# A change to a kernel

A Trainium2 kernel in raw Bass. Each change is traced through the code before it is run; then its result is given, and at the end why.

## The inputs

From the reference program:

~~~python
kernel_name = 'mk_seq_postln_d1_jaxref_r8_237d5a'
~~~

The reference program's inputs, by name, type and shape:

~~~text
L0_attn_x: float32 [2, 1024, 512]
L0_attn_wq: float32 [512, 512]
L0_attn_wk: float32 [512, 512]
L0_attn_wv: float32 [512, 512]
L0_attn_wo: float32 [512, 512]
L0_ffn_ln_w: float32 [512]
L0_ffn_gate_w: float32 [1792, 512]
L0_ffn_up_w: float32 [1792, 512]
L0_ffn_down_w: float32 [512, 1792]
~~~

## The kernel

This version passes the check below. Parts that the changes do not touch are left out, as marked.

~~~python
from contextlib import ExitStack
import concourse.bass as bass
from concourse import mybir
F32 = mybir.dt.float32
F32R = mybir.dt.float32r
ALU = mybir.AluOpType
ACT = mybir.ActivationFunctionType
AX = mybir.AxisListType
P = 128
BATCH, SEQ, DIM = 2, 1024, 512
TOK = BATCH * SEQ
HEADS = 32
HD = DIM // HEADS
HALF = HD // 2
INNER = 1792
KT = DIM // P
IT = INNER // P
BLK = 512
NBLK = TOK // BLK
ST = BLK // P
QB = SEQ // P
SCALE = float(HD) ** -0.5
EPS = 1e-5
MASKED = -1e30
LEAST = -3e38
STEPS = HEADS // 2 * BATCH
SLOTS = 4
PARTS = 4 * HD
MROW = P - 2
def chunks(n):
    return [(c, min(512, n - c)) for c in range(0, n, 512)]
MAX_UNITS = [(qb, h, c, w) for qb in reversed(range(QB)) for c, w in reversed(chunks((qb + 1) * P))
             for h in range(2)]
UNITS = len(MAX_UNITS)
ST_PAIRS = [(kb, c, max(c * BLK, kb * P), (c + 1) * BLK - max(c * BLK, kb * P))
            for kb in range(QB) for c in range(kb * P // BLK, SEQ // BLK)]
PAIRS_STEP = len(ST_PAIRS)
assert UNITS == 2 * PAIRS_STEP
MAX_BANKS, ST_RING, P_RING = 3, 2, 6
PV_LAG = 2
assert UNITS % MAX_BANKS == 0 and PAIRS_STEP % ST_RING == 0 and PAIRS_STEP % P_RING == 0
def pairs_of(kb):
    return [p for p in range(PAIRS_STEP) if ST_PAIRS[p][0] == kb]
def at_least(engine, sem, value):
    if not isinstance(value, int) or value > 0:
        engine.wait_ge(sem, value)
# ... lines 47 to 52 left out
class Place:
    def __init__(self, nc, start):
        self.nc, self.at = nc, start
    def __call__(self, name, shape, dt=F32):
        size = 4
        for n in shape[1:]:
            size *= n
        tensor = self.nc.alloc_sbuf_tensor_at(name, shape, dt, offset=self.at)
        self.at += (size + 31) // 32 * 32
        return tensor
def layer_kernel(nc, x, xT, wqT, wkT, wvT, woT, ln_w, gateT, upT, downT, cos, sin, out):
    ctx = ExitStack()
    with ctx:
        def sem(name):
            return ctx.enter_context(nc.semaphore(name))
        qk_dram = nc.dram_tensor("qk_parts", (2, HEADS, 2, HD, TOK), F32, kind="Internal").ap()
        o_dram = nc.dram_tensor("attn_raw", (HEADS, 2 * HD, TOK), F32, kind="Internal").ap()
        BASE = 16 * 1024 + 256
        fixed = Place(nc, BASE)
        ident = fixed("ident", [P, P])
        lnw_sb = fixed("lnw_sb", [P, KT])
        mhalf = fixed("mhalf", [P, ST])
        stats = fixed("stats", [P, 2, ST, 6])
        mv1 = fixed("mv1", [P, ST, 2])
        mv2 = fixed("mv2", [P, ST, 2])
        var_eps = fixed("var_eps", [P, ST])
        rstd1 = fixed("rstd1", [P, ST])
        ms_eps = fixed("ms_eps", [P, ST])
        rms = fixed("rms", [P, ST])
        var_eps2 = fixed("var_eps2", [P, ST])
        rstd2 = fixed("rstd2", [P, ST])
        o_sb = [fixed(f"o_sb{r}", [P, BLK]) for r in range(2)]
        recip = [fixed(f"recip{r}", [P, BLK]) for r in range(2)]
        TOP = 224 * 1024 - 64
        V_AT = TOP - TOK // P * DIM * 4
        v_sb = Place(nc, V_AT)("v_sb", [P, TOK // P, DIM])
        a = Place(nc, fixed.at)
        w_raw = [a(f"w_raw{n}", [P, KT, DIM]) for n in range(3)]
        x_raw = [a(f"x_raw{j}", [P, KT, BLK]) for j in range(2)]
        w_hi = [a(f"w_hi{n}", [P, KT, DIM], F32R) for n in range(3)]
        w_lo = [a(f"w_lo{n}", [P, KT, DIM], F32R) for n in range(3)]
        x_hi = [a(f"x_hi{j}", [P, KT, BLK], F32R) for j in range(2)]
        x_lo = [a(f"x_lo{j}", [P, KT, BLK], F32R) for j in range(2)]
        cos_sb = a("cos_sb", [P, SEQ])
        sin_sb = a("sin_sb", [P, SEQ])
        term = [a(f"term{n}", [P, BLK]) for n in range(4)]
        rot = [a(f"rot{r}", [P, 2, BLK]) for r in range(2)]
        rot_hi = [a(f"rot_hi{r}", [P, 2, BLK], F32R) for r in range(2)]
        rot_lo = [a(f"rot_lo{r}", [P, 2, BLK], F32R) for r in range(2)]
        assert a.at <= V_AT, a.at
        b = Place(nc, fixed.at)
        gate_sb = b("gate_sb", [P, KT, INNER])
        up_sb = b("up_sb", [P, KT, INNER])
        d = Place(nc, b.at)
        q_st, k_st = [], []
        def stacks(s):
            q_st.append(b(f"q_st{s}", [P, 2, SEQ], F32R))
            k_st.append(b(f"k_st{s}", [P, 2, SEQ], F32R))
        for s in range(2):
            stacks(s)
        masked = [b(f"masked{n}", [P, BLK]) for n in range(MAX_BANKS + 1)]
        for s in range(2, SLOTS):
            stacks(s)
        probs = b("probs", [P, P_RING, 2, BLK])
        v_pair = [b(f"v_pair{r}", [P, QB, 2, 2 * HD]) for r in range(2)]
        mask = b("mask", [P, BLK])
        row_max = b("row_max", [P, 2, 2, QB])
        m_parts = b("m_parts", [P, 2, 2, QB], F32R)
        m_turned = [b(f"m_turned{s}", [P, 32]) for s in range(SLOTS)]
        assert b.at <= V_AT, b.at
        wo_hi = d("wo_hi", [P, KT, DIM], F32R)
        wo_lo = d("wo_lo", [P, KT, DIM], F32R)
        attn_hi = d("attn_hi", [P, KT, BLK], F32R)
        attn = Place(nc, d.at)("attn", [P, KT, BLK])
        attn_lo = d("attn_lo", [P, KT, BLK], F32R)
        norm_tok = attn
        wo_raw = d("res1", [P, ST, DIM])
        res = [d("res0", [P, ST, DIM]), wo_raw]
        nx_hi = [d(f"nx_hi{r}", [P, KT, BLK], F32R) for r in range(2)]
        nx_lo = [d(f"nx_lo{r}", [P, KT, BLK], F32R) for r in range(2)]
# ... lines 133 to 135 left out
        u_lo = [d(f"u_lo{r}", [P, KT, P], F32R) for r in range(2)]
        d_hi = [d(f"d_hi{r}", [P, DIM], F32R) for r in range(2)]
        d_lo = [d(f"d_lo{r}", [P, DIM], F32R) for r in range(2)]
        hid = d("hid", [P, BLK])
        h_hi = [d(f"h_hi{r}", [P, BLK], F32R) for r in range(2)]
        h_lo = [d(f"h_lo{r}", [P, BLK], F32R) for r in range(2)]
        DOWN_AT = TOP - IT * DIM * 4
        down_sb = Place(nc, DOWN_AT)("down_sb", [P, IT, DIM])
        assert d.at <= DOWN_AT, d.at
        psum = ctx.enter_context(nc.psum_tensor("psum", [P, 8, BLK], F32))
        bank = [psum[:, n, :] for n in range(8)]
        proj_ps = [bank[0:2], bank[2:4]]
        v_ps = bank[4:6]
# ... lines 149 to 152 left out
        gate_ps, up_ps = bank[4], bank[5]
        c_ps = bank[6:8]
        tables_in = sem("tables_in")
        w_in = [sem(f"w_in{n}") for n in range(3)]
        x_in = [sem(f"x_in{j}") for j in range(2)]
        w_hi_done = sem("w_hi_done")
        w_lo_done = sem("w_lo_done")
        x_hi_done = sem("x_hi_done")
        x_lo_done = sem("x_lo_done")
        proj_done = sem("proj_done")
        proj_free = sem("proj_free")
        term_done = sem("term_done")
        rot_free = sem("rot_free")
        rot_done = sem("rot_done")
        rot_hi_done = sem("rot_hi_done")
        rot_lo_done = sem("rot_lo_done")
        qk_stored = [sem(f"qk_stored{r}") for r in range(2)]
        v_done = sem("v_done")
        v_free = sem("v_free")
        setup_done = sem("setup_done")
        stack_const = sem("stack_const")
# ... lines 174 to 189 left out
        ffn_w_in = sem("ffn_w_in")
# ... lines 191 to 205 left out
        rstd1_done = sem("rstd1_done")
# ... lines 207 to 224 left out
        rstd2_done = sem("rstd2_done")
        out_ready = sem("out_ready")
        out_stored = [sem(f"out_stored{r}") for r in range(2)]
        def plain(ap):
            return ap.bitcast(F32)
        def by_tile(dram):
            return dram.rearrange("(k p) n -> p k n", p=P)
        xT_tiles, x_tiles, out_tiles = by_tile(xT), by_tile(x), by_tile(out)
        PAIRS = [(0, 0), (0, 1), (1, 0)]
        FFN_STEPS = IT
        def ffn_done(n, i):
            return n * FFN_STEPS + i + 1
        block = ctx.enter_context(nc.Block())
        @block.sync
        def _(sp):
            sp.dma_start(w_raw[0][:], by_tile(wqT)).then_inc(w_in[0], 16)
            sp.dma_start(x_raw[0][:], xT_tiles[:, :, 0:BLK]).then_inc(x_in[0], 16)
            sp.dma_start(cos_sb[:], cos.broadcast_to((P, SEQ))).then_inc(tables_in, 16)
            sp.dma_start(sin_sb[:], sin.broadcast_to((P, SEQ))).then_inc(tables_in, 16)
            sp.dma_start(w_raw[1][:], by_tile(wkT)).then_inc(w_in[1], 16)
            sp.dma_start(w_raw[2][:], by_tile(wvT)).then_inc(w_in[2], 16)
            sp.dma_start(x_raw[1][:], xT_tiles[:, :, BLK:2 * BLK]).then_inc(x_in[1], 16)
            sp.dma_start(lnw_sb[:], ln_w).then_inc(tables_in, 16)
            for tb in range(NBLK):
                if 1 <= tb < NBLK - 1:
                    sp.wait_ge(x_lo_done, KT * tb)
                    sp.dma_start(x_raw[(tb + 1) % 2][:], xT_tiles[:, :, (tb + 1) * BLK:(tb + 2) * BLK])\
                        .then_inc(x_in[(tb + 1) % 2], 16)
                for g in range(4):
                    sp.wait_ge(rot_lo_done, 4 * tb + g + 1)
                    heads = slice(g % 2 * 16, g % 2 * 16 + 16)
                    for e in range(2):
                        for part, src in enumerate((rot_hi[g % 2], rot_lo[g % 2])):
                            sp.dma_start(qk_dram[g // 2, heads, part, e * HALF:(e + 1) * HALF,
                                                 tb * BLK:(tb + 1) * BLK],
                                         plain(src[:, e, :])).then_inc(qk_stored[g % 2], 16)
            for r in range(2):
                sp.wait_ge(qk_stored[r], 1 + 16 * 4 * 2 * NBLK)
            def load(t, j):
                at_least(sp, st_scores, (t - SLOTS + 1) * PAIRS_STEP)
                if isinstance(t, int) and t < SLOTS:
                    sp.wait_ge(stack_const, 2 * (t + 1))
                s, cols = j % SLOTS, slice(j % 2 * SEQ, j % 2 * SEQ + SEQ)
                for h in range(2):
                    head = (t - j % SLOTS) + j // 2 % 2 * 2 + h if not isinstance(t, int) else t // 2 * 2 + h
                    for part in range(2):
                        src = qk_dram[0, bass.ds(head, 1), part, :, cols].broadcast_to((2, HD, SEQ))
                        sp.dma_start(plain(q_st[s][part * 2 * HD:(part + 1) * 2 * HD, h, :]), src)\
                            .then_inc(stack_in[s], 16)
                    src = qk_dram[1, bass.ds(head, 1), :, :, cols].rearrange("o a r n -> o (a r) n")
                    sp.dma_start(plain(k_st[s][0:PARTS, h, :]), src.broadcast_to((2, 2 * HD, SEQ)))\
                        .then_inc(stack_in[s], 16)
            def place_maxima(t, j):
                sp.wait_ge(m_turned_done, t + 1)
                rows = plain(q_st[j % SLOTS][MROW:MROW + 2, :, :]).rearrange(
                    "p h (g c x) -> p (h g) c x", c=4, x=32)
                for c in range(4):
                    sp.dma_start(rows[:, :, c, :], m_turned[j % SLOTS][32 * c:32 * c + 32, :])\
                        .then_inc(m_in[j % SLOTS], 16)
            def store_output(t, j):
                r = j % 2
                sp.wait_ge(o_copied, t + 1)
                if isinstance(t, int):
                    head = t // 2 * 2
                else:
                    head = (t - j) + j // 2 * 2
                for c in range(2):
                    first = r * SEQ + c * BLK
                    sp.dma_start(o_dram[bass.ds(head, 2), :, first:first + BLK],
                                 o_sb[r][c * 64:(c + 1) * 64, :]).then_inc(o_stored[r], 16)
            load(0, 0)
            load(1, 1)
            for t in range(SLOTS):
                if t >= 3:
                    store_output(t - 3, t - 3)
                if t == 1:
                    sp.dma_start(gate_sb[:], by_tile(gateT)).then_inc(ffn_w_in, 16)
                    sp.dma_start(up_sb[:], by_tile(upT)).then_inc(ffn_w_in, 16)
                place_maxima(t, t)
                load(t + 2, t + 2)
            with sp.Fori(1, STEPS // SLOTS - 1) as i:
                for j in range(SLOTS):
                    store_output(i * SLOTS + (j - 3), j - 3)
                    place_maxima(i * SLOTS + j, j)
# ... lines 309 to 314 left out
                place_maxima(t, t)
                if t + 2 < STEPS:
                    load(t + 2, t + 2)
            def load_attn(n, k):
                at_least(sp, attn_scaled, n * KT + k - 1)
                if n and k == 0:
                    sp.wait_ge(turned_done, n * KT)
                cols, heads = slice(n * BLK, (n + 1) * BLK), slice(8 * k, 8 * k + 8)
                sp.dma_start(attn[:, k, :], o_dram[heads, 0:HD, cols]).then_inc(attn_in[k % 2], 16)
                sp.dma_start(recip[k % 2][:], o_dram[heads, HD:2 * HD, cols]).then_inc(attn_in[k % 2], 16)
            def load_res(n):
                if n == 1:
# ... lines 327 to 365 left out
        def _(pool):
# ... lines 367 to 369 left out
            pool.sem_inc(qk_stored[0], 1)
            pool.sem_inc(qk_stored[1], 1)
            pool.sem_inc(down_done, 1)
            nc.gpsimd.memset(mhalf[:], -0.5)
            nc.gpsimd.memset(ident[:], 0.0).then_inc(setup_done, 1)
            pool.wait_ge(setup_done, 1)
            nc.gpsimd.affine_select(out=ident[:], in_=ident[:], compare_op=ALU.not_equal, fill=1.0, base=0,
                                    pattern=[[-1, P]], channel_multiplier=1).then_inc(setup_done, 1)
            with pool.Fori(0, NBLK // 2) as n:
                for j in range(2):
                    for g in range(4):
                        use = n * 8 + j * 4 + g
                        pool.wait_ge(rot_hi_done, use + 1)
                        nc.gpsimd.tensor_tensor(rot_lo[g % 2][:], rot[g % 2][:], plain(rot_hi[g % 2][:]),
                                                ALU.subtract).then_inc(rot_lo_done, 1)
                        pool.wait_ge(rot_lo_done, use + 1)
                        pool.sem_inc(rot_free, 1)
            for r in range(2):
                pool.wait_ge(qk_stored[r], 1 + 16 * 4 * 2 * NBLK)
            pool.wait_ge(v_free, 2 + NBLK * ST)
            for s in range(SLOTS):
                nc.gpsimd.memset(plain(q_st[s][PARTS:P, :, :]), 0.0).then_inc(stack_const, 1)
                nc.gpsimd.memset(plain(k_st[s][PARTS:P, :, :]), 1.0).then_inc(stack_const, 1)
            pool.wait_ge(stack_const, 2 * SLOTS)
            for r in range(2):
                nc.gpsimd.memset(v_pair[r][:], 1.0).then_inc(setup_done, 1)
            nc.gpsimd.memset(mask[:], 0.0).then_inc(setup_done, 1)
            pool.wait_ge(setup_done, 5)
            nc.gpsimd.affine_select(out=mask[:, BLK - P:BLK], in_=mask[:, BLK - P:BLK], compare_op=ALU.is_ge,
                                    fill=MASKED, base=0, pattern=[[-1, P]], channel_multiplier=1)\
                .then_inc(setup_done, 1)
            def step(t, j):
                at_least(pool, pv_done, (t - 1) * QB)
                cols = t // 2 * 2 * HD if isinstance(t, int) else (t - j) * HD + j // 2 * 2 * HD
                src = v_sb[:, j % 2 * QB:(j % 2 + 1) * QB, bass.ds(cols, 2 * HD)]
                nc.gpsimd.tensor_copy(v_pair[j % 2][:, :, :, 0:HD],
                                      src.rearrange("p k (h d) -> p k h d", h=2)).then_inc(v_pair_done, 1)
                for kb in range(QB):
                    p = pairs_of(kb)[0]
                    pool.wait_ge(exp_done, t * PAIRS_STEP + p + 1)
                    pool.sem_inc(pool_waited, 1)
                    p2 = probs[:, p % P_RING, :, 0:P]
                    nc.gpsimd.affine_select(out=p2, in_=p2, compare_op=ALU.is_ge, fill=0.0, base=0,
                                            pattern=[[0, 2], [1, P]], channel_multiplier=-1)\
                        .then_inc(causal_done, 1)
            for_steps(pool, step)
            steps = [0]
            def link(ins):
                steps[0] += 1
                ins.then_inc(pool_step, 1)
                pool.wait_ge(pool_step, steps[0])
            def first_norm(n):
                pool.wait_ge(mv1_done, ST * (n + 1))
                if n:
                    pool.wait_ge(norm_tok_done, ST * n)
                mean_var = mv1[:, :, 1]
                link(nc.gpsimd.tensor_scalar(var_eps[:], mean_var, EPS, None, ALU.add))
                link(nc.gpsimd.tensor_tensor(rstd1[:], var_eps[:], mhalf[:], ALU.pow))
                link(nc.gpsimd.tensor_tensor(ms_eps[:], rstd1[:], rstd1[:], ALU.mult))
                link(nc.gpsimd.tensor_tensor(ms_eps[:], ms_eps[:], mean_var, ALU.mult))
                link(nc.gpsimd.tensor_scalar(ms_eps[:], ms_eps[:], EPS, None, ALU.add))
                nc.gpsimd.tensor_tensor(rms[:], ms_eps[:], mhalf[:], ALU.pow).then_inc(rstd1_done, 1)
            def second_norm(n):
                pool.wait_ge(mv2_done, ST * (n + 1))
                if n:
                    pool.wait_ge(out_ready, ST * n)
                link(nc.gpsimd.tensor_scalar(var_eps2[:], mv2[:, :, 1], EPS, None, ALU.add))
                nc.gpsimd.tensor_tensor(rstd2[:], var_eps2[:], mhalf[:], ALU.pow).then_inc(rstd2_done, 1)
            first_norm(0)
            for n in range(NBLK):
                if n >= 1:
# ... lines 441 to 443 left out
            second_norm(NBLK - 1)
        @block.scalar
        def _(act):
            def weight_hi(n):
                act.wait_ge(w_in[n], 16)
                nc.scalar.copy(w_hi[n][:], w_raw[n][:]).then_inc(w_hi_done, 1)
            for n in range(3):
                weight_hi(n)
            with act.Fori(0, NBLK // 2) as n:
                for j in range(2):
                    act.wait_ge(x_in[j], n * 16 + 16)
                    for k in range(KT):
                        nc.scalar.copy(x_hi[j][:, k, :], x_raw[j][:, k, :]).then_inc(x_hi_done, 1)
                    for g in range(4):
                        act.wait_ge(rot_done, n * 8 + j * 4 + g + 1)
                        act.wait_ge(qk_stored[g % 2], n * 256 + j * 128 + g // 2 * 64 + 1)
                        nc.scalar.copy(rot_hi[g % 2][:], rot[g % 2][:]).then_inc(rot_hi_done, 1)
                    for s in range(ST):
                        act.wait_ge(v_done, n * 8 + j * 4 + s + 1)
                        nc.scalar.copy(v_sb[:, bass.ds(n * 8 + j * 4 + s, 1), :].rearrange("p o n -> p (o n)"),
                                       v_ps[s % 2]).then_inc(v_free, 1)
            def exps(t, first, last):
                for p in range(first, last):
                    kb, c, q0, w = ST_PAIRS[p]
                    scores, to = st_ps[p % ST_RING], probs[:, p % P_RING]
                    act.wait_ge(st_scores, t * PAIRS_STEP + p + 1)
                    skip = P if w == P else 0
                    diagonal = q0 == kb * P
# ... lines 472 to 491 left out
            def step(t, j):
                exps(t, 0, PV_LAG)
                if not (isinstance(t, int) and t == 0):
                    output(t, j)
                exps(t, PV_LAG, PAIRS_STEP)
# ... lines 497 to 505 left out
            def turned_parts(n, ks):
                at_least(act, up_done, (n - 1) * FFN_STEPS)
                for k in ks:
                    act.wait_ge(turned_done, n * KT + k + 1)
                    nc.scalar.activation(nx_hi[n % 2][:, k, :], c_ps[k % 2], ACT.Copy,
                                         scale=lnw_sb[:, k:k + 1]).then_inc(nx_hi_done, 1)
# ... lines 512 to 516 left out
            def silu_of(n, i, r):
                act.wait_ge(gate_done, n * FFN_STEPS + i + 1)
                at_least(act, h_lo_done, n * FFN_STEPS + i)
                nc.scalar.activation(hid[:], gate_ps, ACT.Silu).then_inc(silu_done, 1)
                at_least(act, down_done, n * FFN_STEPS + i)
                src = down_sb[:, i, :] if isinstance(i, int) else \
                    down_sb[:, bass.ds(i, 1), :].rearrange("p o n -> p (o n)")
                nc.scalar.copy(d_hi[r][:], src).then_inc(d_hi_done, 1)
            def ffn_step(n, i, r):
                gate_up_hi(n, i, r)
                silu_of(n, i - 1, 1 - r)
            def ffn_steps(n, first, last):
                with act.Fori(first // 2, last // 2) as i:
                    for r in range(2):
                        ffn_step(n, i * 2 + r, r)
            act.wait_ge(ffn_w_in, 32)
            gate_up_hi(0, 0, 0)
            act.wait_ge(down_in, 16)
            turned_parts(0, range(KT))
            for n in range(NBLK):
# ... lines 537 to 544 left out
                with act.Fori(2, 4) as i:
                    for r in range(2):
                        ffn_step(n, i * 2 + r, r)
                        if r == 0:
                            act.wait_ge(c_done, (n + 1) * ST)
                        attn_part(n + 1, i * 2 + (r - 4))
                ffn_steps(n, 8, 10)
# ... lines 552 to 555 left out
            silu_of(NBLK - 1, IT - 1, 1)
        @block.vector
        def _(dve):
            for n in range(3):
                dve.wait_ge(w_hi_done, n + 1)
                nc.vector.tensor_tensor(w_lo[n][:], w_raw[n][:], plain(w_hi[n][:]), ALU.subtract)\
                    .then_inc(w_lo_done, 1)
            dve.wait_ge(tables_in, 48)
            with dve.Fori(0, NBLK // 2) as n:
                for j in range(2):
                    for k in range(KT):
                        dve.wait_ge(x_hi_done, n * 8 + j * 4 + k + 1)
                        nc.vector.tensor_tensor(x_lo[j][:, k, :], x_raw[j][:, k, :], plain(x_hi[j][:, k, :]),
                                                ALU.subtract).then_inc(x_lo_done, 1)
                    cos_j, sin_j = (t[:, j * BLK:(j + 1) * BLK] for t in (cos_sb, sin_sb))
                    for g in range(4):
                        use = n * 8 + j * 4 + g
                        even, odd = proj_ps[g % 2]
                        dve.wait_ge(proj_done, use + 1)
                        nc.vector.tensor_tensor(term[0][:], even, cos_j, ALU.mult)
                        nc.vector.tensor_tensor(term[1][:], odd, sin_j, ALU.mult)
                        nc.vector.tensor_tensor(term[2][:], even, sin_j, ALU.mult)
                        nc.vector.tensor_tensor(term[3][:], odd, cos_j, ALU.mult).then_inc(term_done, 1)
                        dve.wait_ge(term_done, use + 1)
                        dve.sem_inc(proj_free, 1)
                        dve.wait_ge(rot_free, use + 1)
                        nc.vector.tensor_tensor(rot[g % 2][:, 0, :], term[0][:], term[1][:], ALU.subtract)
                        nc.vector.tensor_tensor(rot[g % 2][:, 1, :], term[2][:], term[3][:], ALU.add)\
                            .then_inc(rot_done, 1)
                        dve.wait_ge(rot_done, use + 1)
            dve.wait_ge(setup_done, 6)
            def step(t, j):
                for u, (qb, h, c, w) in enumerate(MAX_UNITS):
                    diagonal = c + w == (qb + 1) * P
                    dve.wait_ge(max_scores, t * UNITS + u + 1)
                    if diagonal:
                        dve.sem_inc(dve_waited, 1)
                    scores = max_ps[u % MAX_BANKS][:, 0:w]
                    to = row_max[:, c // BLK, h, qb:qb + 1]
                    if diagonal:
                        nc.vector.tensor_tensor_reduce(masked[u % (MAX_BANKS + 1)][:, 0:w], scores, mask[:, BLK - w:BLK], 1.0, LEAST,
                                                       ALU.add, ALU.max, to).then_inc(max_taken, 1)
                    else:
                        nc.vector.tensor_reduce(to, scores, AX.X, ALU.max).then_inc(max_taken, 1)
# ... lines 600 to 652 left out
            def first_norm(n):
                dve.wait_ge(rstd1_done, n + 1)
                for s in range(ST):
                    z = res[n % 2][:, s, :]
                    nc.vector.tensor_scalar(z, z, mv1[:, s, 0:1], rstd1[:, s:s + 1], ALU.subtract, ALU.mult)\
                        .then_inc(norm1_done, 1)
                for s in range(ST):
                    dve.wait_ge(norm1_done, n * ST + s + 1)
                    nc.vector.tensor_scalar(norm_tok[:, s, :], res[n % 2][:, s, :], rms[:, s:s + 1], None,
                                            ALU.mult).then_inc(norm_tok_done, 1)
            def turned_parts(n, ks):
                for k in ks:
                    dve.wait_ge(nx_hi_done, n * KT + k + 1)
                    nc.vector.scalar_tensor_tensor(nx_lo[n % 2][:, k, :], c_ps[k % 2], lnw_sb[:, k:k + 1],
                                                   plain(nx_hi[n % 2][:, k, :]), ALU.mult, ALU.subtract)\
                        .then_inc(nx_lo_done, 1)
# ... lines 669 to 704 left out
            def second_norm(n):
                dve.wait_ge(rstd2_done, n + 1)
                for s in range(ST):
                    z = res[n % 2][:, s, :]
                    nc.vector.tensor_scalar(z, z, mv2[:, s, 0:1], rstd2[:, s:s + 1], ALU.subtract, ALU.mult)\
                        .then_inc(out_ready, 1)
            def ffn_step(n, i, r):
                gate_up_lo(n, i, r)
                hidden(n, i - 1, 1 - r)
# ... lines 714 to 717 left out
            dve.wait_ge(wo_in, 16)
            nc.vector.tensor_copy(wo_hi[:], wo_raw[:]).then_inc(wo_hi_done, 1)
            dve.wait_ge(wo_hi_done, 1)
            nc.vector.tensor_tensor(wo_lo[:], wo_raw[:], plain(wo_hi[:]), ALU.subtract).then_inc(wo_lo_done, 1)
            for k in range(KT):
                attn_scale(0, k, k % 2)
                dve.wait_ge(attn_scaled, k + 1)
                nc.vector.tensor_copy(attn_hi[:, k, :], attn[:, k, :]).then_inc(attn_hi_done, 1)
                attn_part(0, k)
            first_sum(0)
            first_norm(0)
            dve.wait_ge(ffn_w_in, 32)
            dve.wait_ge(down_in, 16)
            gate_up_lo(0, 0, 0)
            turned_parts(0, range(KT))
# ... lines 733 to 767 left out
        def _(pe):
# ... lines 769 to 773 left out
            with pe.Fori(0, NBLK // 2) as n:
                for j in range(2):
                    for g in range(4):
                        use = n * 8 + j * 4 + g
                        w = g // 2
                        pe.wait_ge(w_lo_done, w + 1)
                        pe.wait_ge(proj_free, use + 1)
                        for half in range(2):
                            cols = slice((g % 2 * 2 + half) * P, (g % 2 * 2 + half + 1) * P)
                            for k in range(KT):
                                if g == 0 and half == 0:
                                    pe.wait_ge(x_lo_done, n * 8 + j * 4 + k + 1)
                                mm = product(proj_ps[g % 2][half],
                                             (w_hi[w][:, k, cols], w_lo[w][:, k, cols]),
                                             (x_hi[j][:, k, :], x_lo[j][:, k, :]), k == 0, k == KT - 1)
                        mm.then_inc(proj_done, 1)
                    for s in range(ST):
                        pe.wait_ge(w_lo_done, 3)
                        pe.wait_ge(v_free, n * 8 + j * 4 + s + 1)
                        rows = slice(s * P, (s + 1) * P)
                        for k in range(KT):
                            mm = product(v_ps[s % 2], (x_hi[j][:, k, rows], x_lo[j][:, k, rows]),
                                         (w_hi[2][:, k, :], w_lo[2][:, k, :]), k == 0, k == KT - 1)
                        mm.then_inc(v_done, 1)
            pe.wait_ge(rot_done, 4 * NBLK)
            pe.wait_ge(v_free, 2 + NBLK * ST)
            def max_scores_of(t, j, p):
                s = j % SLOTS
# ... lines 802 to 834 left out
            def step(t, j, maxima=True, late=True, last=True):
                fixed_t = isinstance(t, int)
                if maxima:
                    s = j % SLOTS
                    pe.wait_ge(stack_in[s], t // SLOTS * 96 + 96 if fixed_t else (t - j) * 24 + 96)
                s2 = (j - 2) % SLOTS
                if late:
                    uses = (t - 2) // SLOTS * 64 + 64 if fixed_t else (t - j) * 16 + (j - 2) // SLOTS * 64 + 64
                    pe.wait_ge(m_in[s2], uses)
                for p in range(PAIRS_STEP):
                    if late:
                        st_scores_of(t - 2, s2, p)
                    if maxima:
                        max_scores_of(t, j, p)
                    behind = (p - PV_LAG) % PAIRS_STEP
                    kb = ST_PAIRS[behind][0]
                    if pairs_of(kb)[-1] != behind:
                        continue
                    if p >= PV_LAG and late:
                        values(t - 2, s2, kb)
                    elif p < PV_LAG and (not fixed_t or t >= 3):
                        values(t - 3, (j - 3) % SLOTS, kb)
# ... lines 857 to 938 left out
def kernel(L0_attn_x, L0_attn_wq, L0_attn_wk, L0_attn_wv, L0_attn_wo, L0_ffn_ln_w, L0_ffn_gate_w,
# ... lines 940 to 965 left out
    args = {name: nc.dram_tensor(name, a.shape, mybir.dt.from_np(a.dtype), kind="ExternalInput").ap()
            for name, a in arrays.items()}
    out = nc.dram_tensor("out", (TOK, DIM), F32, kind="ExternalOutput").ap()
# ... lines 969 to 972 left out
~~~

## The check

Each version is built for the chip and then run in the instruction-level simulator with its race detector on. The run must end, and the outputs must be finite and agree with the reference within bounds. A version can fail by a data race, a semaphore race, a deadlock, NaN or inf, wrong values, a read of memory that it has not written, or a refusal by the build. The simulator fills memory that was never written with NaN and refuses most reads of bytes that still belong to an earlier tile.

## Change 1, to the kernel above

~~~diff
--- before.py
+++ after.py
@@ -35,7 +35,7 @@
 ST_PAIRS = [(kb, c, max(c * BLK, kb * P), (c + 1) * BLK - max(c * BLK, kb * P))
             for kb in range(QB) for c in range(kb * P // BLK, SEQ // BLK)]
 PAIRS_STEP = len(ST_PAIRS)
-assert UNITS == 2 * PAIRS_STEP
+assert UNITS == 2 * PAIRS_STEP and SLOTS == KT
 MAX_BANKS, ST_RING, P_RING = 3, 2, 6
 PV_LAG = 2
 assert UNITS % MAX_BANKS == 0 and PAIRS_STEP % ST_RING == 0 and PAIRS_STEP % P_RING == 0
@@ -58,7 +58,7 @@
         for n in shape[1:]:
             size *= n
         tensor = self.nc.alloc_sbuf_tensor_at(name, shape, dt, offset=self.at)
-        self.at += (size + 31) // 32 * 32
+        self.at += (size + 15) // 16 * 16
         return tensor
 def layer_kernel(nc, x, xT, wqT, wkT, wvT, woT, ln_w, gateT, upT, downT, cos, sin, out):
     ctx = ExitStack()
@@ -101,31 +101,41 @@
         rot_lo = [a(f"rot_lo{r}", [P, 2, BLK], F32R) for r in range(2)]
         assert a.at <= V_AT, a.at
         b = Place(nc, fixed.at)
-        gate_sb = b("gate_sb", [P, KT, INNER])
-        up_sb = b("up_sb", [P, KT, INNER])
-        d = Place(nc, b.at)
         q_st, k_st = [], []
-        def stacks(s):
-            q_st.append(b(f"q_st{s}", [P, 2, SEQ], F32R))
-            k_st.append(b(f"k_st{s}", [P, 2, SEQ], F32R))
-        for s in range(2):
-            stacks(s)
-        masked = [b(f"masked{n}", [P, BLK]) for n in range(MAX_BANKS + 1)]
-        for s in range(2, SLOTS):
-            stacks(s)
-        probs = b("probs", [P, P_RING, 2, BLK])
+        q_st.append(b("q_st0", [P, 2, SEQ], F32R))
+        k_st.append(b("k_st0", [P, 2, SEQ], F32R))
+        q_st.append(b("q_st1", [P, 2, SEQ], F32R))
+        assert b.at == fixed.at + 3 * KT * DIM * 4
+        SMALL_AT = b.at
+        mask = b("mask", [P, BLK])
         v_pair = [b(f"v_pair{r}", [P, QB, 2, 2 * HD]) for r in range(2)]
-        mask = b("mask", [P, BLK])
         row_max = b("row_max", [P, 2, 2, QB])
         m_parts = b("m_parts", [P, 2, 2, QB], F32R)
         m_turned = [b(f"m_turned{s}", [P, 32]) for s in range(SLOTS)]
+        K1_AT = b.at
+        k_st.append(b("k_st1", [P, 2, SEQ], F32R))
+        assert b.at <= fixed.at + (3 + 2) * KT * DIM * 4
+        gate_sb = b("gate_sb", [P, KT, INNER])
+        up_sb = b("up_sb", [P, KT, INNER])
+        MASKED_AT = b.at
+        masked = [b(f"masked{n}", [P, BLK]) for n in range(MAX_BANKS + 1)]
+        for s in range(2, SLOTS):
+            q_st.append(b(f"q_st{s}", [P, 2, SEQ], F32R))
+            k_st.append(b(f"k_st{s}", [P, 2, SEQ], F32R))
+        probs = b("probs", [P, P_RING, 2, BLK])
         assert b.at <= V_AT, b.at
-        wo_hi = d("wo_hi", [P, KT, DIM], F32R)
-        wo_lo = d("wo_lo", [P, KT, DIM], F32R)
-        attn_hi = d("attn_hi", [P, KT, BLK], F32R)
-        attn = Place(nc, d.at)("attn", [P, KT, BLK])
-        attn_lo = d("attn_lo", [P, KT, BLK], F32R)
+        early = Place(nc, fixed.at)
+        wo_hi = early("wo_hi", [P, KT, DIM], F32R)
+        wo_lo = early("wo_lo", [P, KT, DIM], F32R)
+        attn_hi = early("attn_hi", [P, KT, BLK], F32R)
+        assert early.at <= SMALL_AT
+        h_hi = [early(f"h_hi{r}", [P, BLK], F32R) for r in range(2)]
+        hid = early("hid", [P, BLK])
+        assert early.at <= K1_AT
+        attn = Place(nc, K1_AT)("attn", [P, KT, BLK])
+        attn_lo = Place(nc, K1_AT)("attn_lo", [P, KT, BLK], F32R)
         norm_tok = attn
+        d = Place(nc, MASKED_AT)
         wo_raw = d("res1", [P, ST, DIM])
         res = [d("res0", [P, ST, DIM]), wo_raw]
         nx_hi = [d(f"nx_hi{r}", [P, KT, BLK], F32R) for r in range(2)]
@@ -136,8 +146,6 @@
         u_lo = [d(f"u_lo{r}", [P, KT, P], F32R) for r in range(2)]
         d_hi = [d(f"d_hi{r}", [P, DIM], F32R) for r in range(2)]
         d_lo = [d(f"d_lo{r}", [P, DIM], F32R) for r in range(2)]
-        hid = d("hid", [P, BLK])
-        h_hi = [d(f"h_hi{r}", [P, BLK], F32R) for r in range(2)]
         h_lo = [d(f"h_lo{r}", [P, BLK], F32R) for r in range(2)]
         DOWN_AT = TOP - IT * DIM * 4
         down_sb = Place(nc, DOWN_AT)("down_sb", [P, IT, DIM])
@@ -153,7 +161,8 @@
         gate_ps, up_ps = bank[4], bank[5]
         c_ps = bank[6:8]
         tables_in = sem("tables_in")
-        w_in = [sem(f"w_in{n}") for n in range(3)]
+        first_in = [sem(f"first_in{k}") for k in range(KT)]
+        w_in = [None] + [sem(f"w_in{n}") for n in range(1, 3)]
         x_in = [sem(f"x_in{j}") for j in range(2)]
         w_hi_done = sem("w_hi_done")
         w_lo_done = sem("w_lo_done")
@@ -237,29 +246,18 @@
         block = ctx.enter_context(nc.Block())
         @block.sync
         def _(sp):
-            sp.dma_start(w_raw[0][:], by_tile(wqT)).then_inc(w_in[0], 16)
-            sp.dma_start(x_raw[0][:], xT_tiles[:, :, 0:BLK]).then_inc(x_in[0], 16)
+            for k in range(KT):
+                sp.dma_start(w_raw[0][:, k, :], by_tile(wqT)[:, k, :]).then_inc(first_in[k], 16)
+                sp.dma_start(x_raw[0][:, k, :], xT_tiles[:, k, 0:BLK]).then_inc(first_in[k], 16)
             sp.dma_start(cos_sb[:], cos.broadcast_to((P, SEQ))).then_inc(tables_in, 16)
             sp.dma_start(sin_sb[:], sin.broadcast_to((P, SEQ))).then_inc(tables_in, 16)
             sp.dma_start(w_raw[1][:], by_tile(wkT)).then_inc(w_in[1], 16)
             sp.dma_start(w_raw[2][:], by_tile(wvT)).then_inc(w_in[2], 16)
             sp.dma_start(x_raw[1][:], xT_tiles[:, :, BLK:2 * BLK]).then_inc(x_in[1], 16)
             sp.dma_start(lnw_sb[:], ln_w).then_inc(tables_in, 16)
-            for tb in range(NBLK):
-                if 1 <= tb < NBLK - 1:
-                    sp.wait_ge(x_lo_done, KT * tb)
-                    sp.dma_start(x_raw[(tb + 1) % 2][:], xT_tiles[:, :, (tb + 1) * BLK:(tb + 2) * BLK])\
-                        .then_inc(x_in[(tb + 1) % 2], 16)
-                for g in range(4):
-                    sp.wait_ge(rot_lo_done, 4 * tb + g + 1)
-                    heads = slice(g % 2 * 16, g % 2 * 16 + 16)
-                    for e in range(2):
-                        for part, src in enumerate((rot_hi[g % 2], rot_lo[g % 2])):
-                            sp.dma_start(qk_dram[g // 2, heads, part, e * HALF:(e + 1) * HALF,
-                                                 tb * BLK:(tb + 1) * BLK],
-                                         plain(src[:, e, :])).then_inc(qk_stored[g % 2], 16)
-            for r in range(2):
-                sp.wait_ge(qk_stored[r], 1 + 16 * 4 * 2 * NBLK)
+            def all_stored(blocks):
+                for r in range(2):
+                    sp.wait_ge(qk_stored[r], 1 + 16 * 4 * 2 * blocks)
             def load(t, j):
                 at_least(sp, st_scores, (t - SLOTS + 1) * PAIRS_STEP)
                 if isinstance(t, int) and t < SLOTS:
@@ -292,16 +290,30 @@
                     first = r * SEQ + c * BLK
                     sp.dma_start(o_dram[bass.ds(head, 2), :, first:first + BLK],
                                  o_sb[r][c * 64:(c + 1) * 64, :]).then_inc(o_stored[r], 16)
-            load(0, 0)
+            for tb in range(NBLK):
+                if 1 <= tb < NBLK - 1:
+                    sp.wait_ge(x_lo_done, KT * tb)
+                    sp.dma_start(x_raw[(tb + 1) % 2][:], xT_tiles[:, :, (tb + 1) * BLK:(tb + 2) * BLK])\
+                        .then_inc(x_in[(tb + 1) % 2], 16)
+                for g in range(4):
+                    if tb == 2 and g == 1:
+                        all_stored(2)
+                        load(0, 0)
+                    sp.wait_ge(rot_lo_done, 4 * tb + g + 1)
+                    heads = slice(g % 2 * 16, g % 2 * 16 + 16)
+                    for e in range(2):
+                        for part, src in enumerate((rot_hi[g % 2], rot_lo[g % 2])):
+                            sp.dma_start(qk_dram[g // 2, heads, part, e * HALF:(e + 1) * HALF,
+                                                 tb * BLK:(tb + 1) * BLK],
+                                         plain(src[:, e, :])).then_inc(qk_stored[g % 2], 16)
+            all_stored(NBLK)
             load(1, 1)
             for t in range(SLOTS):
                 if t >= 3:
                     store_output(t - 3, t - 3)
-                if t == 1:
-                    sp.dma_start(gate_sb[:], by_tile(gateT)).then_inc(ffn_w_in, 16)
-                    sp.dma_start(up_sb[:], by_tile(upT)).then_inc(ffn_w_in, 16)
                 place_maxima(t, t)
                 load(t + 2, t + 2)
+                sp.dma_start(gate_sb[:, t, :], by_tile(gateT)[:, t, :]).then_inc(ffn_w_in, 16)
             with sp.Fori(1, STEPS // SLOTS - 1) as i:
                 for j in range(SLOTS):
                     store_output(i * SLOTS + (j - 3), j - 3)
@@ -315,6 +327,8 @@
                 place_maxima(t, t)
                 if t + 2 < STEPS:
                     load(t + 2, t + 2)
+                k = t - (STEPS - SLOTS)
+                sp.dma_start(up_sb[:, k, :], by_tile(upT)[:, k, :]).then_inc(ffn_w_in, 16)
             def load_attn(n, k):
                 at_least(sp, attn_scaled, n * KT + k - 1)
                 if n and k == 0:
@@ -375,6 +389,12 @@
             pool.wait_ge(setup_done, 1)
             nc.gpsimd.affine_select(out=ident[:], in_=ident[:], compare_op=ALU.not_equal, fill=1.0, base=0,
                                     pattern=[[-1, P]], channel_multiplier=1).then_inc(setup_done, 1)
+            def stack_constants(stacks):
+                for stack in stacks:
+                    nc.gpsimd.memset(plain(stack[PARTS:P, :, :]), 0.0 if stack in q_st else 1.0)\
+                        .then_inc(stack_const, 1)
+            pool.wait_ge(w_lo_done, KT + 2)
+            stack_constants([q_st[0], k_st[0], q_st[1]])
             with pool.Fori(0, NBLK // 2) as n:
                 for j in range(2):
                     for g in range(4):
@@ -384,20 +404,21 @@
                                                 ALU.subtract).then_inc(rot_lo_done, 1)
                         pool.wait_ge(rot_lo_done, use + 1)
                         pool.sem_inc(rot_free, 1)
+            pool.wait_ge(x_lo_done, KT * NBLK)
+            pool.wait_ge(stack_const, 3)
+            nc.gpsimd.memset(mask[:], 0.0).then_inc(setup_done, 1)
+            stack_constants([k_st[1]])
+            pool.wait_ge(setup_done, 3)
+            nc.gpsimd.affine_select(out=mask[:, BLK - P:BLK], in_=mask[:, BLK - P:BLK], compare_op=ALU.is_ge,
+                                    fill=MASKED, base=0, pattern=[[-1, P]], channel_multiplier=1)\
+                .then_inc(setup_done, 1)
+            for r in range(2):
+                nc.gpsimd.memset(v_pair[r][:], 1.0).then_inc(setup_done, 1)
             for r in range(2):
                 pool.wait_ge(qk_stored[r], 1 + 16 * 4 * 2 * NBLK)
             pool.wait_ge(v_free, 2 + NBLK * ST)
-            for s in range(SLOTS):
-                nc.gpsimd.memset(plain(q_st[s][PARTS:P, :, :]), 0.0).then_inc(stack_const, 1)
-                nc.gpsimd.memset(plain(k_st[s][PARTS:P, :, :]), 1.0).then_inc(stack_const, 1)
-            pool.wait_ge(stack_const, 2 * SLOTS)
-            for r in range(2):
-                nc.gpsimd.memset(v_pair[r][:], 1.0).then_inc(setup_done, 1)
-            nc.gpsimd.memset(mask[:], 0.0).then_inc(setup_done, 1)
-            pool.wait_ge(setup_done, 5)
-            nc.gpsimd.affine_select(out=mask[:, BLK - P:BLK], in_=mask[:, BLK - P:BLK], compare_op=ALU.is_ge,
-                                    fill=MASKED, base=0, pattern=[[-1, P]], channel_multiplier=1)\
-                .then_inc(setup_done, 1)
+            stack_constants([q_st[2], k_st[2], q_st[3], k_st[3]])
+            pool.wait_ge(setup_done, 6)
             def step(t, j):
                 at_least(pool, pv_done, (t - 1) * QB)
                 cols = t // 2 * 2 * HD if isinstance(t, int) else (t - j) * HD + j // 2 * 2 * HD
@@ -444,24 +465,28 @@
             second_norm(NBLK - 1)
         @block.scalar
         def _(act):
-            def weight_hi(n):
+            def x_hi_of(tb):
+                if tb:
+                    act.wait_ge(x_in[tb % 2], (tb + 1) // 2 * 16)
+                for k in range(KT):
+                    nc.scalar.copy(x_hi[tb % 2][:, k, :], x_raw[tb % 2][:, k, :]).then_inc(x_hi_done, 1)
+            for k in range(KT):
+                act.wait_ge(first_in[k], 32)
+                nc.scalar.copy(w_hi[0][:, k, :], w_raw[0][:, k, :]).then_inc(w_hi_done, 1)
+                nc.scalar.copy(x_hi[0][:, k, :], x_raw[0][:, k, :]).then_inc(x_hi_done, 1)
+            for n in range(1, 3):
                 act.wait_ge(w_in[n], 16)
                 nc.scalar.copy(w_hi[n][:], w_raw[n][:]).then_inc(w_hi_done, 1)
-            for n in range(3):
-                weight_hi(n)
-            with act.Fori(0, NBLK // 2) as n:
-                for j in range(2):
-                    act.wait_ge(x_in[j], n * 16 + 16)
-                    for k in range(KT):
-                        nc.scalar.copy(x_hi[j][:, k, :], x_raw[j][:, k, :]).then_inc(x_hi_done, 1)
-                    for g in range(4):
-                        act.wait_ge(rot_done, n * 8 + j * 4 + g + 1)
-                        act.wait_ge(qk_stored[g % 2], n * 256 + j * 128 + g // 2 * 64 + 1)
-                        nc.scalar.copy(rot_hi[g % 2][:], rot[g % 2][:]).then_inc(rot_hi_done, 1)
-                    for s in range(ST):
-                        act.wait_ge(v_done, n * 8 + j * 4 + s + 1)
-                        nc.scalar.copy(v_sb[:, bass.ds(n * 8 + j * 4 + s, 1), :].rearrange("p o n -> p (o n)"),
-                                       v_ps[s % 2]).then_inc(v_free, 1)
+            for tb in range(NBLK):
+                for g in range(4):
+                    act.wait_ge(rot_done, tb * 4 + g + 1)
+                    act.wait_ge(qk_stored[g % 2], tb * 128 + g // 2 * 64 + 1)
+                    nc.scalar.copy(rot_hi[g % 2][:], rot[g % 2][:]).then_inc(rot_hi_done, 1)
+                    if g == 0 and tb + 1 < NBLK:
+                        x_hi_of(tb + 1)
+                for s in range(ST):
+                    act.wait_ge(v_done, tb * ST + s + 1)
+                    nc.scalar.copy(v_sb[:, tb * ST + s, :], v_ps[s % 2]).then_inc(v_free, 1)
             def exps(t, first, last):
                 for p in range(first, last):
                     kb, c, q0, w = ST_PAIRS[p]
@@ -529,7 +554,7 @@
                 with act.Fori(first // 2, last // 2) as i:
                     for r in range(2):
                         ffn_step(n, i * 2 + r, r)
-            act.wait_ge(ffn_w_in, 32)
+            act.wait_ge(ffn_w_in, 32 * KT)
             gate_up_hi(0, 0, 0)
             act.wait_ge(down_in, 16)
             turned_parts(0, range(KT))
@@ -556,34 +581,41 @@
             silu_of(NBLK - 1, IT - 1, 1)
         @block.vector
         def _(dve):
-            for n in range(3):
-                dve.wait_ge(w_hi_done, n + 1)
+            def x_lo_of(tb, ks):
+                for k in ks:
+                    dve.wait_ge(x_hi_done, tb * KT + k + 1)
+                    nc.vector.tensor_tensor(x_lo[tb % 2][:, k, :], x_raw[tb % 2][:, k, :],
+                                            plain(x_hi[tb % 2][:, k, :]), ALU.subtract).then_inc(x_lo_done, 1)
+            for k in range(KT):
+                dve.wait_ge(w_hi_done, k + 1)
+                nc.vector.tensor_tensor(w_lo[0][:, k, :], w_raw[0][:, k, :], plain(w_hi[0][:, k, :]),
+                                        ALU.subtract).then_inc(w_lo_done, 1)
+                x_lo_of(0, (k,))
+            for n in range(1, 3):
+                dve.wait_ge(w_hi_done, KT + n)
                 nc.vector.tensor_tensor(w_lo[n][:], w_raw[n][:], plain(w_hi[n][:]), ALU.subtract)\
                     .then_inc(w_lo_done, 1)
             dve.wait_ge(tables_in, 48)
-            with dve.Fori(0, NBLK // 2) as n:
-                for j in range(2):
-                    for k in range(KT):
-                        dve.wait_ge(x_hi_done, n * 8 + j * 4 + k + 1)
-                        nc.vector.tensor_tensor(x_lo[j][:, k, :], x_raw[j][:, k, :], plain(x_hi[j][:, k, :]),
-                                                ALU.subtract).then_inc(x_lo_done, 1)
-                    cos_j, sin_j = (t[:, j * BLK:(j + 1) * BLK] for t in (cos_sb, sin_sb))
-                    for g in range(4):
-                        use = n * 8 + j * 4 + g
-                        even, odd = proj_ps[g % 2]
-                        dve.wait_ge(proj_done, use + 1)
-                        nc.vector.tensor_tensor(term[0][:], even, cos_j, ALU.mult)
-                        nc.vector.tensor_tensor(term[1][:], odd, sin_j, ALU.mult)
-                        nc.vector.tensor_tensor(term[2][:], even, sin_j, ALU.mult)
-                        nc.vector.tensor_tensor(term[3][:], odd, cos_j, ALU.mult).then_inc(term_done, 1)
-                        dve.wait_ge(term_done, use + 1)
-                        dve.sem_inc(proj_free, 1)
-                        dve.wait_ge(rot_free, use + 1)
-                        nc.vector.tensor_tensor(rot[g % 2][:, 0, :], term[0][:], term[1][:], ALU.subtract)
-                        nc.vector.tensor_tensor(rot[g % 2][:, 1, :], term[2][:], term[3][:], ALU.add)\
-                            .then_inc(rot_done, 1)
-                        dve.wait_ge(rot_done, use + 1)
-            dve.wait_ge(setup_done, 6)
+            for tb in range(NBLK):
+                cos_j, sin_j = (t[:, tb % 2 * BLK:(tb % 2 + 1) * BLK] for t in (cos_sb, sin_sb))
+                for g in range(4):
+                    use = tb * 4 + g
+                    even, odd = proj_ps[g % 2]
+                    dve.wait_ge(proj_done, use + 1)
+                    nc.vector.tensor_tensor(term[0][:], even, cos_j, ALU.mult)
+                    nc.vector.tensor_tensor(term[1][:], odd, sin_j, ALU.mult)
+                    nc.vector.tensor_tensor(term[2][:], even, sin_j, ALU.mult)
+                    nc.vector.tensor_tensor(term[3][:], odd, cos_j, ALU.mult).then_inc(term_done, 1)
+                    dve.wait_ge(term_done, use + 1)
+                    dve.sem_inc(proj_free, 1)
+                    dve.wait_ge(rot_free, use + 1)
+                    nc.vector.tensor_tensor(rot[g % 2][:, 0, :], term[0][:], term[1][:], ALU.subtract)
+                    nc.vector.tensor_tensor(rot[g % 2][:, 1, :], term[2][:], term[3][:], ALU.add)\
+                        .then_inc(rot_done, 1)
+                    dve.wait_ge(rot_done, use + 1)
+                    if 1 <= g < 3 and tb + 1 < NBLK:
+                        x_lo_of(tb + 1, (2 * g - 2, 2 * g - 1))
+            dve.wait_ge(setup_done, 4)
             def step(t, j):
                 for u, (qb, h, c, w) in enumerate(MAX_UNITS):
                     diagonal = c + w == (qb + 1) * P
@@ -726,7 +758,7 @@
                 attn_part(0, k)
             first_sum(0)
             first_norm(0)
-            dve.wait_ge(ffn_w_in, 32)
+            dve.wait_ge(ffn_w_in, 32 * KT)
             dve.wait_ge(down_in, 16)
             gate_up_lo(0, 0, 0)
             turned_parts(0, range(KT))
@@ -776,19 +808,21 @@
                     for g in range(4):
                         use = n * 8 + j * 4 + g
                         w = g // 2
-                        pe.wait_ge(w_lo_done, w + 1)
+                        if w:
+                            pe.wait_ge(w_lo_done, KT + w)
                         pe.wait_ge(proj_free, use + 1)
                         for half in range(2):
                             cols = slice((g % 2 * 2 + half) * P, (g % 2 * 2 + half + 1) * P)
                             for k in range(KT):
                                 if g == 0 and half == 0:
+                                    pe.wait_ge(w_lo_done, k + 1)
                                     pe.wait_ge(x_lo_done, n * 8 + j * 4 + k + 1)
                                 mm = product(proj_ps[g % 2][half],
                                              (w_hi[w][:, k, cols], w_lo[w][:, k, cols]),
                                              (x_hi[j][:, k, :], x_lo[j][:, k, :]), k == 0, k == KT - 1)
                         mm.then_inc(proj_done, 1)
                     for s in range(ST):
-                        pe.wait_ge(w_lo_done, 3)
+                        pe.wait_ge(w_lo_done, KT + 2)
                         pe.wait_ge(v_free, n * 8 + j * 4 + s + 1)
                         rows = slice(s * P, (s + 1) * P)
                         for k in range(KT):
~~~

### Trace

1. The diff, in order.
 - The assert gains `SLOTS == KT`; `Place` rounds to 16 bytes instead of 32.
 - Layout: `q_st0`, `k_st0`, `q_st1` come first, then `mask`, `v_pair` and the small tiles, `k_st1`, gate/up, `masked`, stacks 2–3, `probs`; `early`, `attn` and `d` are placed anew.
 - `first_in[k]` replaces `w_in[0]` and the first use of `x_in[0]`.
 - Sync: per-k first loads, `load(0, 0)` moved into block 2, gate/up loaded in slices.
 - Pool: stack constants earlier, `setup_done` renumbered.
 - Scalar and Vector: hi/lo splits by k, with the next block's split inside the current one.
 - `ffn_w_in` target becomes `32 * KT`; `w_lo_done` targets on PE are renumbered.

2. Space, in bytes.
 - `fixed`: 16640 + 512 + 16 + 16 + 192 + 32 + 32 + 6·16 + 4·2048 = 25728. Every start is a multiple of 16, so the 4-byte element alignment in the Trainium skill's SBUF page holds.
 - `q_st0` 25728, `k_st0` 33920, `q_st1` 42112, `SMALL_AT` 50304 = 25728 + 24576, so the equality assert holds.
 - `mask` ends at 52352, `v_pair` at 56448, `row_max` and `m_parts` at 56704, `m_turned` at 57216 = `K1_AT`. `k_st1` ends at 65408 ≤ 66688.
 - gate ends at 94080, up at 122752, `masked` at 130944, stacks at 163712, `probs` at 188288 ≤ 196544.
 - `d`: two res reach 139136, nx 171904. Three of its declaration lines are left out. If they are g_hi, g_lo and u_hi at 4096 each, `u_lo` ends at 188288, `d_hi` 192384, `d_lo` 196480, `h_lo` 200576. `DOWN_AT` is 229312 − 28672 = 200640. It fits by 64 bytes; 32-byte rounding would add 128, which explains the rounding edit.
 - `early`: `attn_hi` ends at 50304; `h_hi` and `hid` end at 56448 ≤ 57216.

3. What did the old layout overlay? `a`: `w_raw` 25728–50304, `x_raw` to 66688, `w_hi` to 91264, `w_lo` to 115840, `x_hi` to 132224, `x_lo` to 148608, tables to 156800, `term` to 164992, `rot` to 173184, `rot_hi` to 181376, `rot_lo` to 189568. Steps 6–10 test new occupants against these.

4. First loads. `first_in[k]` receives two DMAs, 32 in all, and Scalar waits for 32, the full count the DMA page demands. `w_hi_done` runs 1–4 for weight 0, then 5 and 6; Vector waits `k + 1` and `KT + n` = 5, 6. `w_lo_done` likewise ends at 6. PE waits `k + 1` for g = 0, 5 for w = 1, 6 for v. Each count names one producer in order. `x_in[0]` now first rises for block 2: `(2 + 1) // 2 * 16` = 16; block 1 needs 16 and block 3 needs 32 on `x_in[1]`. These agree.

5. Does the prefetched split overwrite live `x_hi`? At block tb, Scalar writes `x_hi[(tb + 1) % 2]`, last read by PE for block tb − 1. Scalar had waited `v_done` to 4·tb at the end of that block, after all those matmuls. Vector's `x_lo` write follows `x_hi_done`, thus the same event. `x_raw[0]` for block 2 is loaded after `x_lo_done >= 4`, block 3 after 8. For progress: at tb = 2 Scalar waits for `x_in[1]` 32, whose DMA needs `x_lo_done` 8, produced inside tb = 1, and sync past block 1's stores, which need only block 1's `rot_lo`. No cycle.

6. Constants over raw weights. Pool waits `w_lo_done >= KT + 2` before clearing rows 64–127 of `q_st0`, `k_st0`, `q_st1`, which lie exactly on `w_raw[0..2]`. Six Vector subtractions, each behind its Scalar copy, are the last readers. That wait depends on nothing from Pool, so it ends. `stack_const` order is q0, k0, q1, k1, q2, k2, q3, k3; the loads' targets 2, 4, 6, 8 match. The `stack in q_st` test finds q tiles by identity and gives them 0.0; distinct k handles get 1.0.

7. Is `load(0, 0)` too early? It sits at tb = 2, g = 1, with `all_stored(2)` = 257 per semaphore. Four DMAs of tb = 2, g = 0 have already been issued on `qk_stored[0]`; might their increments fill 257 while older stores are in flight? Scalar's `act.wait_ge(qk_stored[g % 2], tb * 128 + g // 2 * 64 + 1)` is 257 for that g, and the new stores need `rot_lo_done` 9, behind that copy. So all 256 old increments plus Pool's 1 had landed before any new one was issued. On `qk_stored[1]` nothing newer has been issued, and 257 is its full total. The load reads columns 0–1023, blocks 0 and 1 only; concurrent stores touch columns from 1024. Destination rows 0–63 of `w_raw[0]` and `w_raw[1]` are dead through `stack_const` 2. The suspicion closes.

8. The second Pool group. `mask`, `v_pair`, the small tiles and `k_st1` lie on `x_raw`; Pool waits `x_lo_done >= 16`, after every DMA, copy and subtraction there. `setup_done`: ident 1, 2; mask memset 3; mask select 4; `v_pair` 5, 6. Pool waits 3 before the select, Vector waits 4 before reading `mask`, Pool waits 6 before its copy into `v_pair`. Other waiters, if any, are left out. Stacks 2–3 follow `v_free` 18 and all rotations, so `x_hi`, `x_lo`, tables and `term` are finished.

9. Step 0 of PE can now start before all stores end. It still waits `rot_done` 16 and `v_free` 18, so the projection PSUM banks and `x_hi` under `masked` are free. `probs` lies on `rot_hi`/`rot_lo`: scores for step 0 wait on `m_in`, issued by sync only after `all_stored(NBLK)`, so the store DMAs have finished reading.

10. Gate slices: t = 0..3, after `place_maxima(t)`, whose `m_turned_done` follows PE's projections; they cover `w_hi`, `w_lo` and the end of `x_raw[1]`, all dead. Up slices: the tail's header is left out, but the Fori ends at t = 27, so t = 28..31 gives k = 0..3. Eight DMAs × 16 = 128 = `32 * KT`.

11. Late overlays: `wo_hi`, `wo_lo`, `attn_hi` and `attn` remain on q0, k0, q1, k1, and `res1` on `masked`, the same pairings as before, and the waits keep their targets. `hid` and `h_hi` now cover `v_pair` and `mask`; `hid` is written behind `gate_done`, which PE issues after its last `values`, and `mask` was last read in the maxima. The writer of `h_hi` is left out.

12. The riskiest access is the early `load(0, 0)`, closed by Scalar's wait at 257 before new stores exist. No fault was found; remaining doubt is the 64-byte margin resting on left-out declarations. The forecast is a pass.

Verdict before the run: it passes the check (chance of passing: 87 in 100).

### Result

The version was refused by the build.

~~~text
AssertionError: SBUF tensor mhalf_51 offset=17168 not aligned to 32
  line 1003, in kernel: layer_kernel(nc, **args, out=out)
  line 74, in layer_kernel: mhalf = fixed("mhalf", [P, ST])
  line 60, in __call__: tensor = self.nc.alloc_sbuf_tensor_at(name, shape, dt, offset=self.at)
~~~

## Trying a fix

The build says that `mhalf` would start at 17168, which is not a multiple of 32. `BASE` is 16640, `ident` ends at 17152 and the 16 bytes of `lnw_sb` give 17168. The change's rounding to 16 in `Place` set this off; step 2 held the starts only to element alignment. Every `Place` start needs 32, so the old rounding has to return. It pads eight 16-byte tiles and moves the layout up by 128 bytes. With the likely sizes of the left-out `d` tiles, `h_lo` would then end at 200704, 64 past `DOWN_AT` 200640. Two scratch tiles can go: `var_eps` and `var_eps2` can be held in `rstd1` and `rstd2`, whose rewriting is already guarded by the waits at the head of each norm. That frees 64 bytes and keeps the new layout whole.

~~~diff
--- before.py
+++ after.py
@@ -59,5 +59,5 @@
             size *= n
         tensor = self.nc.alloc_sbuf_tensor_at(name, shape, dt, offset=self.at)
-        self.at += (size + 15) // 16 * 16
+        self.at += (size + 31) // 32 * 32
         return tensor
 def layer_kernel(nc, x, xT, wqT, wkT, wvT, woT, ln_w, gateT, upT, downT, cos, sin, out):
@@ -76,9 +76,7 @@
         mv1 = fixed("mv1", [P, ST, 2])
         mv2 = fixed("mv2", [P, ST, 2])
-        var_eps = fixed("var_eps", [P, ST])
         rstd1 = fixed("rstd1", [P, ST])
         ms_eps = fixed("ms_eps", [P, ST])
         rms = fixed("rms", [P, ST])
-        var_eps2 = fixed("var_eps2", [P, ST])
         rstd2 = fixed("rstd2", [P, ST])
         o_sb = [fixed(f"o_sb{r}", [P, BLK]) for r in range(2)]
@@ -445,6 +443,6 @@
                     pool.wait_ge(norm_tok_done, ST * n)
                 mean_var = mv1[:, :, 1]
-                link(nc.gpsimd.tensor_scalar(var_eps[:], mean_var, EPS, None, ALU.add))
-                link(nc.gpsimd.tensor_tensor(rstd1[:], var_eps[:], mhalf[:], ALU.pow))
+                link(nc.gpsimd.tensor_scalar(rstd1[:], mean_var, EPS, None, ALU.add))
+                link(nc.gpsimd.tensor_tensor(rstd1[:], rstd1[:], mhalf[:], ALU.pow))
                 link(nc.gpsimd.tensor_tensor(ms_eps[:], rstd1[:], rstd1[:], ALU.mult))
                 link(nc.gpsimd.tensor_tensor(ms_eps[:], ms_eps[:], mean_var, ALU.mult))
@@ -455,6 +453,6 @@
                 if n:
                     pool.wait_ge(out_ready, ST * n)
-                link(nc.gpsimd.tensor_scalar(var_eps2[:], mv2[:, :, 1], EPS, None, ALU.add))
-                nc.gpsimd.tensor_tensor(rstd2[:], var_eps2[:], mhalf[:], ALU.pow).then_inc(rstd2_done, 1)
+                link(nc.gpsimd.tensor_scalar(rstd2[:], mv2[:, :, 1], EPS, None, ALU.add))
+                nc.gpsimd.tensor_tensor(rstd2[:], rstd2[:], mhalf[:], ALU.pow).then_inc(rstd2_done, 1)
             first_norm(0)
             for n in range(NBLK):
~~~

All starts become multiples of 32; `fixed` ends at 25792, `SMALL_AT` is 50368 and `K1_AT` 57280. `h_lo` likely ends at exactly 200640, which the assert allows. The in-place pow reads its input behind `link`, as `ms_eps` already does. The risks are a left-out use of a removed name, a larger left-out tile, and a late overlay whose guard is left out, since `res1` now lies on `masked` instead of `probs`. A pass is likelier. Chance of passing: 77 in 100.

The patched version failed with a data race.

~~~text
RaceCondition: Serialization hazard (Pool instruction with Q7 core 4 writing SBUF partitions 64-79 then Pool instruction with Q7 core 0 writing SBUF partitions 64-79): the earlier instruction is Pool instruction #8 and engine Pool is only synchronized with Pool instructions through #6 when the current instruction issues; two Q7 cores both reading, or both writing, the same 16 SBUF partitions at the same time can corrupt data and hang the Pool engine (seen on trn2 hardware). Make the Pool engine wait for the earlier instruction's completion before it issues the current one.
Earlier instruction:
I-686 :  PL TensorScalarAffineSelect out=[dt.float32@ident_49_set:[[128, 128], [1, 128]]] in=[R[Pool_val_1065353216_687], dt.float32@ident_49_set:[[128, 128], [1, 128]]] base=0 pattern=[[-1, 128]] channel_multiplier=1 compare_op=AluOpType.not_equal fill_value=nan  update:S[setup_done]++1
[cut]
~~~

### A second try, on top of the first

The first fault is gone: the build now places every tile, and a race that it hid shows. Pool instruction #8 is a memset's predecessor, the `affine_select` on `ident`: it starts at partition 0, so core 4 writes 64-79. The next instruction is the first memset of `stack_constants`, on rows from `PARTS` = 64, where core 0 writes 64-79. Pool has waited only through #6, likely the `ident` memset. The change moved these memsets here, and `w_lo_done` says nothing of Pool. A wait for `setup_done` 2 closes it. The same slip stands wherever the start partition switches: `q_st1` memset to the rotation loop, `mask` memset to `k_st1`, `k_st1` to the `mask` select, `v_pair` to stacks 2 and 3, and those to `step`. Each switch needs the full count of what went before.

~~~diff
--- before.py
+++ after.py
@@ -393,5 +393,7 @@
                         .then_inc(stack_const, 1)
             pool.wait_ge(w_lo_done, KT + 2)
+            pool.wait_ge(setup_done, 2)
             stack_constants([q_st[0], k_st[0], q_st[1]])
+            pool.wait_ge(stack_const, 3)
             with pool.Fori(0, NBLK // 2) as n:
                 for j in range(2):
@@ -404,8 +406,8 @@
                         pool.sem_inc(rot_free, 1)
             pool.wait_ge(x_lo_done, KT * NBLK)
-            pool.wait_ge(stack_const, 3)
             nc.gpsimd.memset(mask[:], 0.0).then_inc(setup_done, 1)
+            pool.wait_ge(setup_done, 3)
             stack_constants([k_st[1]])
-            pool.wait_ge(setup_done, 3)
+            pool.wait_ge(stack_const, 4)
             nc.gpsimd.affine_select(out=mask[:, BLK - P:BLK], in_=mask[:, BLK - P:BLK], compare_op=ALU.is_ge,
                                     fill=MASKED, base=0, pattern=[[-1, P]], channel_multiplier=1)\
@@ -416,6 +418,7 @@
                 pool.wait_ge(qk_stored[r], 1 + 16 * 4 * 2 * NBLK)
             pool.wait_ge(v_free, 2 + NBLK * ST)
+            pool.wait_ge(setup_done, 6)
             stack_constants([q_st[2], k_st[2], q_st[3], k_st[3]])
-            pool.wait_ge(setup_done, 6)
+            pool.wait_ge(stack_const, 2 * SLOTS)
             def step(t, j):
                 at_least(pool, pv_done, (t - 1) * QB)
~~~

Each added wait counts increments that Pool's own earlier instructions make: 2, 3 and 6 on `setup_done`, 3, 4 and 8 on `stack_const`. None can block, and no increment changes its order or target, so the waits of sync and Vector stand. Every printed switch between start partitions 0 and 64 is then behind completion. What remains is the late overlays: `res1` on `masked` and `wo_hi` on `q_st0` rest on waits that are left out. Chance of passing: 79 in 100.

The patched version passed the check.

The run passes the check and was not made on a chip. It confirms the first try's rounding and the second try's Pool waits together; none of the hunks was tested alone. That the dropped tiles were needed for space rests on guessed sizes of left-out `d` tiles. The first try was wrong that `res1` lay on `probs` before the change: `d` began right after `up_sb`, so `wo_hi`, `wo_lo`, `attn_hi` and `attn` lay on the four tiles of stacks 0 and 1, and `res1` lay on `masked`, as it does now. The patch cures both faults. It keeps the change's layout and gives up two scratch tiles and Pool's overlap between neighbouring instructions at those switches. The printed code shows no further such switch.

## Why change 1 failed

The deciding rule comes from the message: as this kernel calls it, the builder's allocator takes only SBUF offsets that are multiples of 32. The operand rule on the Trainium skill's SBUF page asks only for a multiple of the element size, which the refused offset meets. Before the change, `(size + 31) // 32 * 32` together with a `BASE` that is itself such a multiple kept every start legal.

The second rule also comes from a message. Two Pool instructions whose operands start at different partitions may put two Q7 cores on the same 16 partitions, and Pool's program order does not keep them apart; a wait for the earlier one's completion or an explicit drain does. The wait may reach that completion through another engine, but the waits for `w_lo_done` and `v_free` here do not: nothing behind them waits for the Pool instruction just before. Before the change, the rotation loop waited for its own `rot_lo_done` after each subtraction, so the row-64 memsets that followed it were safe, and the wait for `2 * SLOTS` on `stack_const` stood before the next full-height memset. The change split that one group and spread it among full-height instructions without such waits.

On a chip. The build refuses this version, so no program exists and nothing reaches a chip.

The trace in hindsight. Step 2 went wrong first. It said "Every start is a multiple of 16, so the 4-byte element alignment in the Trainium skill's SBUF page holds" and took the operand rule as the allocator's whole rule; what `alloc_sbuf_tensor_at` demands was not asked. The removed rounding to 32 was a printed warning, and the step read the edit only as a way to save space. Its sum for `fixed`, 25728, is right, but those offsets never existed in a built kernel.

Steps 6 and 8 missed the second fault. They checked the new Pool memsets against the earlier users of the bytes on other engines, and against the order of the counts, but not against Pool's own neighbouring instructions, whose start partition switches between 0 and 64.

Step 5 has a slip that played no part: it says `x_lo_done` 8 is produced inside tb = 1, but Vector calls `x_lo_of(tb + 1, ...)` for block 1 inside tb = 0, so the count comes earlier and its finding of no cycle stands. Step 12 placed the risk in `load(0, 0)` and the 64-byte margin; neither was what stopped a run.

To carry over. When a change loosens the rounding in a helper that computes explicit SBUF offsets, compute the first few offsets and treat the old rounding as a possible allocator requirement: here the builder demands multiples of 32, though operands need only element alignment. When it also moves Pool instructions, compare each with its Pool neighbours: where different start partitions put two Q7 cores on the same 16 partitions, both reading or both writing, the later instruction needs a wait that covers the earlier one's completion, or an explicit drain, and so does a read of what a different core wrote.
